# A change to a kernel

A Trainium2 kernel in raw Bass. Each change is traced through the code before it is run; then its result is given, and at the end why.

## The inputs

From the reference program:

~~~python
kernel_name = 'mk_gnn_preln_d1_gnn_r64_4ef14d'
~~~

The reference program's inputs, by name, type and shape:

~~~text
x: float32 [100000, 64]
src: int32 [50000]
dst: int32 [50000]
edge_attr_32: float32 [50000, 32]
L0_gnn_W1: float32 [64, 64]
L0_gnn_b1: float32 [64]
L0_gnn_We1: float32 [32, 64]
L0_gnn_att1: float32 [64]
L0_gnn_bias1: float32 [64]
L0_gnn_W2: float32 [64, 64]
L0_gnn_b2: float32 [64]
L0_gnn_We2: float32 [32, 64]
L0_gnn_att2: float32 [64]
L0_gnn_bias2: float32 [64]
~~~

## The kernel

This version passes the check below. Parts that the changes do not touch are left out, as marked.

~~~python
from contextlib import ExitStack
import concourse.bass as bass
# ... lines 3 to 8 stand in the diff
P = 128
T = 8
D = 64
DE = 32
W = D + DE
NEG_SLOPE = 0.2
EPS = 1e-5
# ... lines 16 to 18 left out
LN_STEPS = 19
SM_STEPS = 7
AG_STEPS = 11
AT_STEPS = 4
def gnn_kernel(nc, x, src, dst, ea, W1, b1, We1, att1, bias1, W2, b2, We2, att2, bias2, out):
# ... lines 24 to 26 left out
    U = C // T
# ... lines 28 to 33 left out
    F = T * D
# ... lines 35 to 43 left out
    with ExitStack() as ctx:
        def sb(name, shape, dt=F32):
            return ctx.enter_context(nc.sbuf_tensor(name, shape, dt))
# ... lines 47 to 67 left out
        iota_p = sb("iota_p", [P, 1])
# ... lines 69 to 77 left out
        w2d = sb("w2d", [P, P])
        w12 = sb("w12", [P, P])
# ... lines 80 to 82 left out
        vecs = sb("vecs", [P, 4])
        vsum = sb("vsum", [P, 1])
        vrep = sb("vrep", [P, P])
        zb = sb("zb", [P, 2])
# ... lines 87 to 94 stand in the diff
        LA = sb("LA", [P, 2, T, DE])
        ST = sb("ST", [P, 2, W, T])
        H1 = sb("H1", [P, 2, T, D])
        ZE = sb("ZE", [P, 2, F])
        TD = sb("TD", [P, 2, 2, F])
        OD = sb("OD", [P, 2, 2 * T, D])
        EL = sb("EL", [P, 2, F])
# ... lines 102 to 108 stand in the diff
        nmr = sb("nmr", [P, 2, 4 * T])
        htd = sb("htd", [P, 2, F])
        hts = sb("hts", [P, 2, F])
        mz = sb("mz", [P, 4, F])
        V = sb("V", [P, W, T])
        RM = sb("RM", [P, W, T])
        h1t = sb("h1t", [P, F])
        tmpf = sb("tmpf", [P, 2, T, D])
        fin = sb("fin", [P, 4, T])
        pT = [ps(f"pT{i}", [P, F]) for i in range(2)]
        pM = ps("pM", [P, F])
        pS = ps("pS", [P, F])
        pY = ps("pY", [P, 2, F])
        pZ = ps("pZ", [P, F])
# ... lines 123 to 129 left out
        xh = sb("xh", [P, D])
        hh = sb("hh", [P, D])
# ... lines 132 to 141 left out
        fixv = sb("fixv", [P, 2, D])
        fixt = sb("fixt", [D, P])
        zfix = sb("zfix", [P, D])
        tailc = sb("tailc", [P, D])
# ... lines 146 to 152 stand in the diff
        names = {}
        class Sems:
# ... lines 155 to 169 left out
        def known(k, n):
            return not isinstance(k, int) or k >= n
# ... lines 172 to 177 left out
        def wait(eng, signal, value, went_on):
            eng.wait_ge(signal, value)
            if not isinstance(value, int):
                eng.sem_inc(went_on, 1)
        block = ctx.enter_context(nc.Block())
        @block.sync
        def _(sp):
            wait(sp, s["pads_set"], 1, s["sp_went_on"])
# ... lines 186 to 200 left out
            for g in range(2):
                q = slice(g * D, (g + 1) * D)
                sp.dma_start(w1d[q, q], W1).then_inc(s["weights_in"], 16)
                sp.dma_start(w2d[q, q], W2).then_inc(s["weights_in"], 16)
                for l, (we_l, att_l) in enumerate(((We1, att1), (We2, att2))):
                    sp.dma_start(attp[q, l, g:g + 1], att_l.rearrange("(p c) -> p c", c=1)).then_inc(s["weights_in"], 16)
# ... lines 207 to 213 stand in the diff
            def load_unit(k, r):
# ... lines 215 to 221 stand in the diff
                                 ).then_inc(s[f"dense_in{r}"], 16)
                    sp.dma_start(X[0:TAILP, r, 3 * T:4 * T, :], x[n0 + DB:N, :].rearrange("(p t) d -> p t d", p=TAILP)
                                 ).then_inc(s[f"dense_in{r}"], 16)
                else:
                    for b in range(2):
                        sp.dma_start(X[:, r, (2 + b) * T:(3 + b) * T, :],
                                     x[bass.ds(n0 + b * DB, DB), :].rearrange("(p t) d -> p t d", p=P)
                                     ).then_inc(s[f"dense_in{r}"], 16)
                if not known(k, 2):
                    wait(sp, s["ea_padded"], 32, s["sp_went_on"])
                else:
                    wait(sp, s["ea_turned"], k - 1, s["sp_went_on"])
                    wait(sp, s["attr_step"], (k - 1) * AT_STEPS, s["sp_went_on"])
                sp.dma_start(EA[:, r, :, :].rearrange("p t f -> p (t f)"),
                             ea_cols[:, bass.ds(k * (T * DE), T * DE)]).then_inc(s[f"ea_in{r}"], 16)
            def turn(k, r):
                if not isinstance(k, int) or k + 1 < U:
                    load_unit(k + 1, 1 - r)
                if not isinstance(k, int) or k < U:
                    wait(sp, s[f"gathered{r}"], gathered(k, r), s["sp_went_on"])
                    sp.dma_start(xd_all[bass.ds(k * P, P), :],
                                 X[:, r, T:2 * T, :].rearrange("p t d -> p (t d)")).then_inc(s[f"xd_saved{r}"], 16)
                    wait(sp, s["el_ready"], k + 1, s["sp_went_on"])
                    sp.dma_start(el_all[bass.ds(k * P, P), :], EL[:, r, :]).then_inc(s[f"el_saved{r}"], 16)
                    wait(sp, s["z_dense_ready"], k + 1, s["sp_went_on"])
# ... lines 247 to 313 left out
            for r in range(2):
                wait(sp, s[f"out_dense_saved{r}"], 32 * ((U + 1 - r) // 2), s["sp_went_on"])
                wait(sp, s[f"state2_saved{r}"], 16 * ((U + 1 - r) // 2), s["sp_went_on"])
            wait(sp, s["out_fixed"], 16, s["sp_went_on"])
        @block.gpsimd
        def _(pool):
            pool.memset(ident[:, :], 0.0).then_inc(s["ident_zero"], 1)
            wait(pool, s["ident_zero"], 1, s["pool_went_on"])
# ... lines 322 to 332 left out
                                        in_offset=None, bounds_check=limit, oob_is_err=False).then_inc(signal, 16)
# ... lines 334 to 340 stand in the diff
                wait(pool, s["gidx_ready"], k + 1, s["pool_went_on"])
                for t in range(2 * T):
                    gather(X[:, r, t, :], x, gidx[:, r, t:t + 1], s[f"gathered{r}"])
            wait(pool, s["gat_i_ready"], 2, s["pool_went_on"])
            turns(pool, 0, 3, U, turn)
            for r in range(2):
                wait(pool, s[f"state_saved{r}"], 16 * ((U + 1 - r) // 2), s["pool_went_on"])
            wait(pool, s["head_idx"], 1, s["pool_went_on"])
            gather(HB[:, :], st_all, smi[:, 0:1], s["head_in"])
            gather(xh[:, :], x, smi[:, 1:2], s["head_in"])
            for r in range(2):
                wait(pool, s[f"z_dense_saved{r}"], 32 * ((U + 1 - r) // 2), s["pool_went_on"])
                wait(pool, s[f"z_edge_saved{r}"], 16 * ((U + 1 - r) // 2), s["pool_went_on"])
            wait(pool, s["zfix_ready"], 1, s["pool_went_on"])
            scatter(z_all, smi[:, 3:4], zfix[:, :], s["z_patched"], U * P * T - 1)
            scatter(z_tab, smi[:, 2:3], zfix[:, :], s["z_fixed"], N - 1)
            wait(pool, s["z_fixed"], 16, s["pool_went_on"])
            gather(tailc[:, :], z_tab, smi[:, 4:5], s["tail_in"])
            gather(zh[:, :], z_tab, smi[:, 1:2], s["zh_in"])
            def turn2(k, r):
                u = (U - 1) - k
                if known(k, 2):
                    wait(pool, s[f"z_scattered{r}"], scattered(k - 2, r), s["pool_went_on"])
# ... lines 364 to 404 left out
        def link(eng, name, ins, also=None, n=1):
            links[name] = links.get(name, 0) + 1
            ins.then_inc(s[name], 1)
            eng.wait_ge(s[name], links[name])
            if also is not None:
                eng.sem_inc(also, n)
        links = {}
        def bc(ap, n):
            return ap.unsqueeze(2).to_broadcast([P, ap.shape[1], n])
        def weave(*chains):
            chains = list(chains)
            while chains:
                for c in list(chains):
                    if next(c, "end") == "end":
                        chains.remove(c)
        def softmax_logits(dve, k, q, n):
# ... lines 421 to 426 left out
            base = n * SM_STEPS
# ... lines 428 to 430 left out
            dve.wait_ge(step, base + 1)
            dve.tensor_tensor(dx[0], m_all[:, a], far[:, a], ALU.add).then_inc(step, 1)
            dve.tensor_tensor(dx[1], L, m, ALU.subtract).then_inc(step, 1)
            dve.tensor_tensor(mx8[:, :], m, Ls, ALU.max).then_inc(step, 1)
            yield
            dve.wait_ge(step, base + 4)
            dve.tensor_tensor(dx[0], dx[0], m, ALU.subtract).then_inc(step, 1)
# ... lines 438 to 444 stand in the diff
            base = n * AG_STEPS
# ... lines 446 to 452 stand in the diff
            dve.wait_ge(step, base + 2)
            dve.scalar_tensor_tensor(out=V[:, 0:D, 0], in0=prev, scalar=EX[:, q, 0:1], in1=V[:, 0:D, 0],
                                     op0=ALU.mult, op1=ALU.add).then_inc(step, 1)
            dve.tensor_tensor(fin[:, 0, :], den_all[:, b], ex[2], ALU.mult).then_inc(step, 1)
            yield
            dve.wait_ge(step, base + 4)
            dve.wait_ge(s["decay_ready"], n + 1)
            before_state()
            dve.tensor_tensor_scan(acc.rearrange("p f t -> p (f t)"), RM[:, 0:D, :].rearrange("p f t -> p (f t)"),
                                   V[:, 0:D, :].rearrange("p f t -> p (f t)"), 0.0, ALU.mult, ALU.add
                                   ).then_inc(step, 1)
            dve.tensor_tensor(fin[:, 0, :], fin[:, 0, :], ex[3], ALU.add).then_inc(step, 1)
            yield
            dve.wait_ge(step, base + 6)
            dve.reciprocal(fin[:, 1, :], fin[:, 0, :]).then_inc(step, 1)
            yield
            dve.wait_ge(step, base + 7)
            dve.tensor_tensor(fin[:, 2, :], ex[2], fin[:, 1, :], ALU.mult).then_inc(step, 1)
            dve.tensor_tensor(fin[:, 3, :], ex[3], fin[:, 1, :], ALU.mult).then_inc(step, 1)
            yield
# ... lines 473 to 479 stand in the diff
        def _(dve):
# ... lines 481 to 504 left out
            link(dve, "setup", dve.tensor_copy(dext[:, 1:C + 1], dst_i[:, :]))
            link(dve, "setup", dve.tensor_copy(dext[:, 0:1], edge_i[:, 0:1]))
            link(dve, "setup", dve.tensor_copy(dext[:, C + 1:C + 2], edge_i[:, 1:2]))
            link(dve, "setup", dve.tensor_copy(gat_i[:, :, 0, :], src_i[:, :].rearrange("p (u t) -> p u t", t=T)))
            link(dve, "setup", dve.tensor_scalar(gat_i[:, :, 1, :], dext[:, 1:C + 1].rearrange("p (u t) -> p u t", t=T),
                              float(N - 1), None, ALU.min), s["gat_i_ready"], 2)
            link(dve, "setup", dve.tensor_tensor(same[:, 0:C], dext[:, 1:C + 1], dext[:, 0:C], ALU.is_equal))
            link(dve, "setup", dve.tensor_tensor(notlast[:, :], dext[:, 1:C + 1], dext[:, 2:C + 2], ALU.is_equal))
            link(dve, "setup", dve.tensor_scalar(eq0[:, :], dext[:, 1:C + 1], dext[:, 1:2], None, ALU.is_equal))
            link(dve, "setup", dve.tensor_copy(sm[:, 0:1], same[:, 0:1]))
            link(dve, "setup", dve.tensor_copy(sm[:, 1:2], eq0[:, C - 1:C]))
            link(dve, "setup", dve.tensor_scalar(lastm[:, :], notlast[:, :], -1.0, 1.0, ALU.mult, ALU.add))
            link(dve, "setup", dve.memset(same[:, 0:1], 0.0))
            link(dve, "setup", dve.tensor_scalar(far[:, :], same[:, 0:C], 1.0, -FAR, ALU.subtract, ALU.mult))
            link(dve, "setup", dve.tensor_scalar(tmpc[:, :], same[:, 1:C + 1], -1.0, 1.0, ALU.mult, ALU.add))
            link(dve, "setup", dve.tensor_scalar(tmpd[:, :], eq0[:, :], sm[:, 0:1], None, ALU.mult))
            link(dve, "setup", dve.tensor_tensor_scan(cnt[:, :], same[:, 0:C], ones[:, 0:1].to_broadcast([P, C]), 0.0,
                                                      ALU.mult, ALU.add))
            link(dve, "setup", dve.reciprocal(rcnt[:, :], cnt[:, :]))
            link(dve, "setup", dve.tensor_scalar(tmpd[:, :], tmpd[:, :], -1.0, 1.0, ALU.mult, ALU.add))
            link(dve, "setup", dve.tensor_tensor(hend[:, :], eq0[:, :], tmpc[:, :], ALU.mult))
            link(dve, "setup", dve.tensor_tensor(tmpd[:, :], tmpd[:, :], lastm[:, :], ALU.mult))
            link(dve, "setup", dve.scalar_tensor_tensor(out=tmpd[:, :], in0=dext[:, 1:C + 1], scalar=SKIP,
                                                        in1=tmpd[:, :], op0=ALU.subtract, op1=ALU.mult))
            link(dve, "setup", dve.tensor_scalar(sca_i[:, :], tmpd[:, :], SKIP, None, ALU.add))
            dve.wait_ge(s["iotas"], 2)
            link(dve, "setup", dve.tensor_tensor(tmpc[:, :], hend[:, :], iota_c[:, :], ALU.mult))
            link(dve, "setup", dve.tensor_reduce(sm[:, 2:3], tmpc[:, :], AX_X, ALU.add))
            link(dve, "setup", dve.tensor_tensor(tmpc[:, :], hend[:, :], lastm[:, :], ALU.mult))
            link(dve, "setup", dve.tensor_reduce(sm[:, 3:4], tmpc[:, :], AX_X, ALU.add))
            link(dve, "setup", dve.tensor_copy(smi[:, 5:6], sm[:, 2:3]))
            link(dve, "setup", dve.tensor_scalar(smi[:, 0:1], smi[:, 5:6], 3, None, ALU.logical_shift_right))
            link(dve, "setup", dve.tensor_copy(sm[:, 4:5], smi[:, 0:1]))
            link(dve, "setup", dve.scalar_tensor_tensor(out=sm[:, 5:6], in0=sm[:, 4:5], scalar=-float(T),
                                                        in1=sm[:, 2:3], op0=ALU.mult, op1=ALU.add))
            link(dve, "setup", dve.tensor_scalar(mask8[:, :], iota_c[:, 0:T], sm[:, 5:6], None, ALU.is_equal))
            link(dve, "setup", dve.scalar_tensor_tensor(out=sm[:, 6:7], in0=sm[:, 4:5], scalar=float(P),
                                                        in1=iota_p[:, :], op0=ALU.mult, op1=ALU.add))
            link(dve, "setup", dve.tensor_copy(smi[:, 0:1], sm[:, 6:7]))
            link(dve, "setup", dve.scalar_tensor_tensor(out=sm[:, 7:8], in0=sm[:, 6:7], scalar=float(T), in1=sm[:, 5:6],
                                     op0=ALU.mult, op1=ALU.add))
            link(dve, "setup", dve.tensor_tensor(sm[:, 8:9], sm[:, 3:4], sm[:, 0:1], ALU.mult))
            link(dve, "setup", dve.scalar_tensor_tensor(out=sm[:, 9:10], in0=dext[:, 1:2], scalar=SKIP,
                                                        in1=sm[:, 8:9], op0=ALU.subtract, op1=ALU.mult))
            link(dve, "setup", dve.tensor_scalar(smi[:, 2:3], sm[:, 9:10], SKIP, None, ALU.add))
            link(dve, "setup", dve.scalar_tensor_tensor(out=sm[:, 9:10], in0=sm[:, 7:8], scalar=SKIP,
                                                        in1=sm[:, 8:9], op0=ALU.subtract, op1=ALU.mult))
            link(dve, "setup", dve.tensor_scalar(smi[:, 3:4], sm[:, 9:10], SKIP, None, ALU.add))
            link(dve, "setup", dve.tensor_scalar(smi[:, 1:2], dext[:, 1:2], float(N - 1), None, ALU.min))
            link(dve, "setup", dve.tensor_scalar(smi[:, 4:5], dext[:, C:C + 1], float(N - 1), None, ALU.min))
            link(dve, "setup", dve.tensor_tensor(sm[:, 10:11], sm[:, 0:1], sm[:, 1:2], ALU.mult))
            link(dve, "setup", dve.tensor_scalar(sm[:, 11:12], sm[:, 10:11], 1.0, -FAR, ALU.subtract, ALU.mult))
            link(dve, "setup", dve.tensor_scalar(sm[:, 12:13], sm[:, 0:1], 1.0, -FAR, ALU.subtract, ALU.mult), s["head_idx"], 1)
# ... lines 558 to 564 left out
            link(dve, "setup", dve.tensor_scalar(zb[:, 0:1], vecs[:, 0:1], 2.0, None, ALU.mult))
            link(dve, "setup", dve.tensor_tensor(cb[:, :], rows[:, 0, :], rows[:, 1, :], ALU.add))
            link(dve, "setup", dve.tensor_tensor(vsum[:, :], vecs[:, 0:1], vecs[:, 1:2], ALU.add))
            link(dve, "setup", dve.tensor_scalar(vrep[:, :], ones[:, :], vsum[:, 0:1], None, ALU.mult), s["weights_made"], 1)
            dve.wait_ge(s["w1_turned"], 1)
# ... lines 570 to 577 stand in the diff
                base = k * AT_STEPS
                Va = V[:, D:W, :]
                dve.wait_ge(s[f"ea_in{r}"], dma_uses(k, r))
                dve.tensor_copy(Va.rearrange("p f t -> p t f"), EA[:, r, :, :]).then_inc(step, 1)
                yield
                dve.wait_ge(step, base + 1)
                dve.scalar_tensor_tensor(out=V[:, D:W, 0], in0=ST[:, 1 - r, D:W, T - 1],
                                         scalar=same[:, bass.ds(k * T, 1)], in1=V[:, D:W, 0],
                                         op0=ALU.mult, op1=ALU.add).then_inc(step, 1)
                yield
                dve.wait_ge(step, base + 2)
                dve.wait_ge(s["mask_spread"], k + 1)
                if known(k, 2):
                    dve.wait_ge(s[f"state_saved{r}"], dma_uses(k - 2, r))
                dve.tensor_tensor_scan(ST[:, r, D:W, :].rearrange("p f t -> p (f t)"),
                                       RM[:, D:W, :].rearrange("p f t -> p (f t)"),
                                       Va.rearrange("p f t -> p (f t)"), 0.0, ALU.mult, ALU.add).then_inc(step, 1)
                yield
                dve.wait_ge(step, base + 3)
                if known(k, 2):
                    dve.wait_ge(s["ea_turned"], k - 1)
# ... lines 599 to 635 stand in the diff
                yield
                dve.wait_ge(step, base + 3)
                dve.scalar_tensor_tensor(out=t[3], in0=t[1], scalar=0.25, in1=t[1],
                                         op0=ALU.mult, op1=ALU.mult).then_inc(step, 1)
                dve.tensor_scalar(t[4], t[2], 1.0 / D, EPS, ALU.mult, ALU.add).then_inc(step, 1)
                dve.tensor_scalar(mean, t[0], 0.5, None, ALU.mult).then_inc(step, 1)
                yield
                dve.wait_ge(step, base + 6)
                dve.tensor_tensor(t[5], t[3], t[4], ALU.add).then_inc(step, 1)
                yield
                dve.wait_ge(step, base + 7)
                dve.tensor_scalar(t[6].bitcast(I32), t[5].bitcast(I32), 1, None,
                                  ALU.logical_shift_right).then_inc(step, 1)
                yield
                dve.wait_ge(step, base + 8)
                dve.tensor_scalar(rs.bitcast(I32), t[6].bitcast(I32), -1.0, RSQRT_MAGIC,
                                  ALU.mult, ALU.add).then_inc(step, 1)
                yield
                n = 9
                for _ in range(3):
                    dve.wait_ge(step, base + n)
                    dve.scalar_tensor_tensor(out=t[0], in0=rs, scalar=-0.5, in1=rs,
                                             op0=ALU.mult, op1=ALU.mult).then_inc(step, 1)
                    yield
                    dve.wait_ge(step, base + n + 1)
                    dve.tensor_tensor(t[1], t[0], t[5], ALU.mult).then_inc(step, 1)
                    yield
                    dve.wait_ge(step, base + n + 2)
                    dve.scalar_tensor_tensor(out=rs, in0=t[1], scalar=1.5, in1=rs,
                                             op0=ALU.add, op1=ALU.mult).then_inc(step, 1)
# ... lines 666 to 672 stand in the diff
            def edge_rows(k, r):
                if known(k, 2):
                    dve.wait_ge(s["hd_turned"], k - 1)
                for side in range(2):
# ... lines 677 to 691 stand in the diff
                    dve.wait_ge(s[f"out_dense_saved{r}"], dma_uses(k - 2, r, 32))
# ... lines 693 to 728 stand in the diff
                    weave(mean1(k - 1, 1 - r))
# ... lines 730 to 750 left out
            def seam(layer, rT):
# ... lines 752 to 780 left out
                if layer == 0:
                    for a, b in ((D, W), (W + 1, W + 2)):
                        link(dve, "seam", dve.scalar_tensor_tensor(out=HS[:, a:b], in0=CS[:, a:b], scalar=sm[:, 0:1],
# ... lines 784 to 812 stand in the diff
                    dve.wait_ge(s["zh_in"], 16)
# ... lines 814 to 817 left out
                link(dve, "seam", dve.tensor_tensor(sm[:, 17:18], sm[:, 16:17], sm[:, 15:16], ALU.subtract))
# ... lines 819 to 825 left out
                link(dve, "seam", dve.tensor_scalar(fixv[:, 0, :], HS[:, 0:D], sm[:, 19:20], None, ALU.mult))
                link(dve, "seam", dve.scalar_tensor_tensor(out=fixv[:, 1, :], in0=node[:, :], scalar=sm[:, 20:21],
                                                           in1=fixv[:, 0, :], op0=ALU.mult, op1=ALU.add))
# ... lines 829 to 835 stand in the diff
                u = (U - 1) - k
                a = bass.ds(u * T, T)
                base = k * (T + 1)
# ... lines 839 to 843 left out
                for n, t in enumerate(reversed(range(T))):
                    prev = ZB[:, r, t + 1, :] if t + 1 < T else (ZB[:, 1 - r, 0, :] if known(k, 1) else tailc[:, :])
                    wait(dve, s["back_step"], base + n + 1, s["dve_went_on"])
# ... lines 847 to 849 left out
                wait(dve, s["back_step"], base + T + 1, s["dve_went_on"])
                dve.sem_inc(s["zd_ready"], 1)
            turns(dve, 0, 3, U, turn2)
# ... lines 853 to 876 stand in the diff
                act.wait_ge(s["soft_step"], n * SM_STEPS + SM_STEPS)
                act.activation(EX[:, q, :], DX[:, q, :], ACT.Exp).then_inc(s["exps_ready"], 1)
                act.wait_ge(s["exps_ready"], n + 1)
                if known(n, 1):
                    act.wait_ge(s["agg_step"], (n - 1) * AG_STEPS + 5)
                act.activation(RM[:, 0:D, 1:T], EX[:, q, 1:T].unsqueeze(1).to_broadcast([P, D, T - 1]),
                               ACT.Copy).then_inc(s["decay_ready"], 1)
# ... lines 884 to 891 left out
            def mask(k):
                if known(k, 1):
                    act.wait_ge(s["attr_step"], (k - 1) * AT_STEPS + 3)
                act.activation(RM[:, D:W, 1:T],
                               same[:, bass.ds(k * T + 1, T - 1)].unsqueeze(1).to_broadcast([P, DE, T - 1]),
                               ACT.Copy).then_inc(s["mask_spread"], 1)
            def dense_rows(k, r, b):
                if b == 0:
                    act.wait_ge(s["stats_step"], k * LN_STEPS + LN_STEPS)
                    if known(k, 2):
                        act.wait_ge(s["dense1_turned"], k - 1)
                for t in range(b * T, (b + 1) * T):
                    c = slice(2 * T + t, 2 * T + t + 1)
                    last = act.activation(HD[:, r, t, :], X[:, r, 2 * T + t, :], ACT.Relu,
# ... lines 906 to 923 stand in the diff
                for b in range(2):
# ... lines 925 to 927 left out
                    act.activation(htd[:, b, :], pT[1 - b][:, :], ACT.Copy).then_inc(s[f"dense{b}_out"], 1)
                act.wait_ge(s["z_dense_made"], k + 1)
                if known(k, 2):
                    act.wait_ge(s[f"z_dense_saved{r}"], dma_uses(k - 2, r, 32))
# ... lines 932 to 939 stand in the diff
                    act.wait_ge(s["z_edge_made"], k)
                act.activation(h1t[:, :], pT[1][:, :], ACT.Copy).then_inc(s["h1t_ready"], 1)
# ... lines 942 to 944 left out
                act.activation(ZE[:, r, :], pZ[:, :], ACT.Copy).then_inc(s["z_edge_ready"], 1)
            act.wait_ge(s["consts_ready"], 1)
# ... lines 947 to 982 left out
        def _(pe):
            def turned(to, tile, signal):
                for j in range(F // P):
                    last = pe.transpose(to[:, j * P:(j + 1) * P], tile[:, j * P:(j + 1) * P], ident[:, :])
                last.then_inc(signal, 1)
            def flat(ap):
                return ap.rearrange("p t d -> p (t d)")
            def logits(n, q, layer):
                for i, ready in enumerate(("mz_m", "mz_s")):
# ... lines 992 to 994 left out
                    for j in range(T // 2):
                        c = q * 2 * T + i * T + 2 * j
                        for h in range(2):
                            last = pe.matmul(pL[:, c:c + 2], mz[:, 2 * i + h, j * P:(j + 1) * P], attr[:, layer, h, :],
                                             start=(h == 0), stop=(h == 1))
                last.then_inc(s["logits_ready"], 1)
# ... lines 1001 to 1016 stand in the diff
                pe.wait_ge(s["attr_step"], k * AT_STEPS + AT_STEPS)
                pe.wait_ge(s["hs_out"], k + 1)
                for i, tile in enumerate((EA, LA)):
                    tile = flat(tile[:, r, :, :])
                    for j in range(2):
                        last = pe.transpose(pT[0][:, (2 * i + j) * P:(2 * i + j + 1) * P],
                                            tile[:, j * P:(j + 1) * P], ident[:, :])
                last.then_inc(s["ea_turned"], 1)
# ... lines 1025 to 1030 left out
                for j in range(T // 2):
                    last = pe.matmul(pM[:, j * P:(j + 1) * P], we[:, 0, j % 2, :],
                                     EL[:, r, j // 2 * P:(j // 2 + 1) * P], start=False, stop=True,
                                     skip_group_check=True)
                last.then_inc(s["rows_m"], 1)
# ... lines 1036 to 1038 left out
                for j in range(T // 2):
                    last = pe.matmul(pS[:, j * P:(j + 1) * P], we[:, 0, j % 2, :],
                                     EL[:, r, (2 + j // 2) * P:(3 + j // 2) * P], start=False,
                                     stop=True, skip_group_check=True)
                last.then_inc(s["rows_s"], 1)
                pe.wait_ge(s["dense0_normed"], k + 1)
                turned(pT[1], flat(HD[:, r, 0:T, :]), s["dense0_turned"])
                logits(k, r, 0)
                pe.wait_ge(s["dense_normed"], k + 1)
                turned(pT[0], flat(HD[:, r, T:2 * T, :]), s["dense1_turned"])
                if known(k, 1):
                    pe.wait_ge(s["z_dense_ready"], k)
# ... lines 1051 to 1058 stand in the diff
                if turns_ahead:
                    pe.wait_ge(s["dense0_out"], k + 2)
                turned(pT[1], flat(H1[:, r, :, :]), s["h1_turned"])
                pe.wait_ge(s["h1t_ready"], k + 1)
# ... lines 1063 to 1070 stand in the diff
                    unit(k, r)
                if known(k, 1):
                    edges(k - 1, 1 - r, not isinstance(k, int) or k < U)
# ... lines 1074 to 1076 left out
            def seam(layer):
                pe.wait_ge(s["tails_ready"], layer + 1)
                for i, c in enumerate((14, 11, 10)):
                    last = pe.transpose(pS[0:1, i * P:(i + 1) * P], sm[:, c:c + 1], ident[:, :])
                last.then_inc(s["rows_turned"], 1)
                pe.transpose(pT[0][0:W + 2, 0:P], TS[:, :], ident[:, :]).then_inc(s["tails_turned"], 1)
# ... lines 1083 to 1090 left out
                pe.transpose(pS[:, 3 * P:3 * P + 1], row[:, 1, 0:P], ident[0:1, 0:1]).then_inc(s["carries_turned"], 1)
# ... lines 1092 to 1102 left out
                for h in range(2):
                    last = pe.matmul(pL[:, 4 * T:4 * T + 1], srz[:, h, :], attr[0:D, layer, h, 0:1],
# ... lines 1105 to 1112 left out
            def turn3(k, r):
# ... lines 1114 to 1118 left out
                for j in range(T // 2):
# ... lines 1120 to 1122 left out
                    last = pe.matmul(pM[:, c], we[:, 1, j % 2, :], EL[:, r, j // 2 * P:(j // 2 + 1) * P],
# ... lines 1124 to 1126 left out
                for j in range(T // 2):
                    c = slice(j * P, (j + 1) * P)
                    pe.matmul(pS[:, c], zd[:, c], ident2[:, :], start=True, stop=False)
                    last = pe.matmul(pS[:, c], we[:, 1, j % 2, :], EL[:, r, (2 + j // 2) * P:(3 + j // 2) * P],
# ... lines 1131 to 1153 left out
~~~

## The check

Each version is built for the chip and then run in the instruction-level simulator with its race detector on. The run must end, and the outputs must be finite and agree with the reference within bounds. A version can fail by a data race, a semaphore race, a deadlock, NaN or inf, wrong values, a read of memory that it has not written, or a refusal by the build. The simulator fills memory that was never written with NaN and refuses most reads of bytes that still belong to an earlier tile.

## Change 1, to the kernel above

~~~diff
--- before.py
+++ after.py
@@ -3,6 +3,7 @@
 from concourse import mybir
 F32 = mybir.dt.float32
 I32 = mybir.dt.int32
+BF16 = mybir.dt.bfloat16
 ALU = mybir.AluOpType
 ACT = mybir.ActivationFunctionType
 AX_X = mybir.AxisListType.X
@@ -87,8 +88,12 @@
         rows = sb("rows", [P, 2, D])
         cb = sb("cb", [P, D])
         ones = sb("ones", [P, P])
+        ones_h = sb("ones_h", [P, P], BF16)
+        cb3 = sb("cb3", [P, F], BF16)
+        part = sb("part", [P, 3, D], BF16)
+        rest = sb("rest", [P, 3, D])
+        third = sb("third", [P, 3])
         X = sb("X", [P, 2, 4 * T, D])
-        XC = sb("XC", [P, 2, 2 * T, D])
         H = sb("H", [P, 2, 2 * T, D])
         HD = sb("HD", [P, 2, 2 * T, D])
         EA = sb("EA", [P, 2, T, DE])
@@ -102,7 +107,7 @@
         DX = sb("DX", [P, 2, 4 * T])
         EX = sb("EX", [P, 2, 4 * T])
         stats = sb("stats", [P, 4 * T, 6])
-        lnb = sb("lnb", [P, 2, 8, 2 * T])
+        lnb = sb("lnb", [P, 8, 4 * T])
         meanb = sb("meanb", [P, 2, 4 * T])
         mx8 = sb("mx8", [P, T])
         rstd = sb("rstd", [P, 2, 4 * T])
@@ -146,7 +151,6 @@
         ZS = sb("ZS", [P, 2, T, D])
         ZD = sb("ZD", [P, 2, T, D])
         XR = sb("XR", [P, 2, T, D])
-        XRC = sb("XRC", [P, 2, T, D])
         OE = sb("OE", [P, 2, T, D])
         ZL = sb("ZL", [P, 2, T, D])
         ZB = sb("ZB", [P, 2, T, D])
@@ -207,7 +211,7 @@
                     for v in range(2):
                         q2 = slice(v * D + g * DE, v * D + (g + 1) * DE)
                         sp.dma_start(we[q2, l, v, q], we_l).then_inc(s["weights_in"], 16)
-                for c, v in enumerate((b1, bias1, b2)):
+                for c, v in enumerate((b1, bias1, bias2)):
                     sp.dma_start(vecs[q, c:c + 1], v.rearrange("(p c) -> p c", c=1)).then_inc(s["weights_in"], 16)
             for c, v in enumerate((b2, bias2)):
                 sp.dma_start(rows[:, c, :], v.rearrange("(p c) -> p c", p=1).to_broadcast([P, D])).then_inc(s["weights_in"], 16)
@@ -215,7 +219,7 @@
                 if known(k, 2):
                     wait(sp, s["dense_stats"], k - 1, s["sp_went_on"])
                     wait(sp, s["dense_normed"], k - 1, s["sp_went_on"])
-                    wait(sp, s["xc_ready"], k - 1, s["sp_went_on"])
+                    wait(sp, s["out_dense_done"], k - 1, s["sp_went_on"])
                 n0 = k * (2 * DB)
                 if isinstance(k, int) and k == U - 1:
                     sp.dma_start(X[:, r, 2 * T:3 * T, :], x[n0:n0 + DB, :].rearrange("(p t) d -> p t d", p=P)
@@ -334,7 +338,7 @@
             def turn(k, r):
                 if known(k, 2):
                     wait(pool, s["stats_read"], k - 1, s["pool_went_on"])
-                    wait(pool, s["edges_step"], (k - 1) * 6, s["pool_went_on"])
+                    wait(pool, s["edges_step"], (k - 1) * 4, s["pool_went_on"])
                     wait(pool, s[f"xd_saved{r}"], dma_uses(k - 2, r), s["pool_went_on"])
                 pool.tensor_copy(gidx[:, r, :], gat_i[:, bass.ds(k, 1), :, :].rearrange("p u s t -> p (u s t)")
                                  ).then_inc(s["gidx_ready"], 1)
@@ -438,7 +442,7 @@
             dve.tensor_tensor(dx[2], m, mx8[:, :], ALU.subtract).then_inc(step, 1)
             dve.tensor_tensor(dx[3], Ls, mx8[:, :], ALU.subtract).then_inc(step, 1)
             yield
-        def aggregate(dve, k, q, n, hs, hd, before_state):
+        def aggregate(dve, k, q, n, hs, hd, relu, before_state):
             b = bass.ds(k * T + 1, T)
             ex = [EX[:, q, i * T:(i + 1) * T] for i in range(4)]
             step = s["agg_step"]
@@ -446,7 +450,12 @@
             acc = ST[:, q, 0:D, :]
             prev = ST[:, 1 - q, 0:D, T - 1]
             dve.wait_ge(s["exps_ready"], n + 1)
-            dve.tensor_tensor(V[:, 0:D, :].rearrange("p f t -> p t f"), hs, bc(ex[1], D), ALU.mult).then_inc(step, 1)
+            if relu:
+                dve.scalar_tensor_tensor(out=V[:, 0:D, :].rearrange("p f t -> p t f"), in0=hs, scalar=0.0,
+                                         in1=bc(ex[1], D), op0=ALU.max, op1=ALU.mult).then_inc(step, 1)
+            else:
+                dve.tensor_tensor(V[:, 0:D, :].rearrange("p f t -> p t f"), hs, bc(ex[1], D), ALU.mult
+                                  ).then_inc(step, 1)
             dve.tensor_tensor_scan(den_all[:, b], ex[0], ex[1], den_all[:, bass.ds(k * T, 1)],
                                    ALU.mult, ALU.add).then_inc(step, 1)
             yield
@@ -473,7 +482,11 @@
             dve.wait_ge(step, base + 9)
             dve.tensor_tensor(tmpf[:, 0, :, :], acc.rearrange("p f t -> p t f"), bc(fin[:, 2, :], D),
                               ALU.mult).then_inc(step, 1)
-            dve.tensor_tensor(tmpf[:, 1, :, :], hd, bc(fin[:, 3, :], D), ALU.mult).then_inc(step, 1)
+            if relu:
+                dve.scalar_tensor_tensor(out=tmpf[:, 1, :, :], in0=hd, scalar=0.0, in1=bc(fin[:, 3, :], D),
+                                         op0=ALU.max, op1=ALU.mult).then_inc(step, 1)
+            else:
+                dve.tensor_tensor(tmpf[:, 1, :, :], hd, bc(fin[:, 3, :], D), ALU.mult).then_inc(step, 1)
             yield
             dve.wait_ge(step, base + 11)
         @block.vector
@@ -570,8 +583,20 @@
             link(dve, "setup", dve.tensor_copy(w1t[:, :], pT[0][:, 0:P]), s["w1t_ready"], 1)
             dve.wait_ge(s["w12_made"], 1)
             link(dve, "setup", dve.tensor_copy(w12[:, :], pT[1][:, 0:P]))
-            link(dve, "setup", dve.tensor_scalar(zb[:, 1:2], pM[:, 0:1], vecs[:, 2:3], 2.0, ALU.add, ALU.mult))
-            link(dve, "setup", dve.tensor_tensor(cb[:, :], cb[:, :], pS[:, 0:D], ALU.add), s["consts_ready"], 1)
+            link(dve, "setup", dve.tensor_scalar(zb[:, 1:2], vecs[:, 2:3], -2.0, None, ALU.mult))
+            link(dve, "setup", dve.tensor_tensor(cb[:, :], cb[:, :], pS[:, 0:D], ALU.add))
+            for i in range(3):
+                left = cb[:, :] if i == 0 else rest[:, i - 1, :]
+                link(dve, "setup", dve.tensor_copy(part[:, i, :], left))
+                link(dve, "setup", dve.tensor_tensor(rest[:, i, :], left, part[:, i, :], ALU.subtract))
+                link(dve, "setup", dve.tensor_scalar(third[:, i:i + 1], iota_p[:, :], float(i), None, ALU.is_equal))
+                link(dve, "setup", dve.tensor_scalar(part[:, i, :], part[:, i, :], third[:, i:i + 1], None, ALU.mult))
+            link(dve, "setup", dve.tensor_tensor(part[:, 0, :], part[:, 0, :], part[:, 1, :], ALU.add))
+            link(dve, "setup", dve.tensor_tensor(part[:, 0, :], part[:, 0, :], part[:, 2, :], ALU.add))
+            link(dve, "setup", dve.tensor_copy(ones_h[:, :], ones[:, :]))
+            link(dve, "setup", dve.tensor_copy(cb3[:, :].rearrange("p (a d) -> p a d", d=D),
+                                               part[:, 0, :].unsqueeze(1).to_broadcast([P, T, D])),
+                 s["consts_ready"], 1)
             dve.wait_ge(s["consts_ready"], 1)
             def edge_attrs(k, r):
                 step = s["attr_step"]
@@ -599,37 +624,23 @@
                 dve.tensor_tensor(LA[:, r, :, :], ST[:, r, D:W, :].rearrange("p f t -> p t f"),
                                   bc(rcnt[:, bass.ds(k * T, T)], DE), ALU.mult).then_inc(step, 1)
                 yield
-            def edge_stats(k, r):
+            def row_stats(k, r):
                 dve.wait_ge(s[f"gathered{r}"], gathered(k, r))
                 for t in range(2 * T):
                     last = dve.bn_stats(stats[:, t, :], X[:, r, t, :])
                 last.then_inc(s["stats_read"], 1)
-                dve.wait_ge(s["stats_read"], k + 1)
-            def dense_stats(k, r):
                 dve.wait_ge(s[f"dense_in{r}"], dma_uses(k, r, 32))
                 for t in range(2 * T, 4 * T):
                     last = dve.bn_stats(stats[:, t, :], X[:, r, t, :])
-                    if t + 1 < 4 * T:
-                        yield
                 last.then_inc(s["dense_stats"], 1)
-                yield
-            def dense_out_terms(k, r):
-                if known(k, 2):
-                    dve.wait_ge(s["out_dense_done"], k - 1)
-                for b in range(2):
-                    c = slice(b * T, (b + 1) * T)
-                    last = dve.tensor_tensor(XC[:, r, c, :], X[:, r, (2 + b) * T:(3 + b) * T, :],
-                                             cb[:, :].unsqueeze(1).to_broadcast([P, T, D]), ALU.add)
-                    if b == 0:
-                        yield
-                last.then_inc(s["xc_ready"], 1)
-                yield
-            def norm_chain(k, r, tiles, step, buf):
+                dve.wait_ge(s["dense_stats"], k + 1)
+            def norm_chain(k, r):
                 base = k * LN_STEPS
-                me, ve, mo, vo = (stats[:, tiles, c] for c in (1, 2, 4, 5))
-                t = [lnb[:, buf, i, :] for i in range(7)]
-                rs = rstd[:, r, tiles]
-                mean = meanb[:, r, tiles]
+                step = s["stats_step"]
+                me, ve, mo, vo = (stats[:, :, c] for c in (1, 2, 4, 5))
+                t = [lnb[:, i, :] for i in range(7)]
+                rs = rstd[:, r, :]
+                mean = meanb[:, r, :]
                 dve.tensor_tensor(t[0], me, mo, ALU.add).then_inc(step, 1)
                 dve.tensor_tensor(t[1], me, mo, ALU.subtract).then_inc(step, 1)
                 dve.tensor_tensor(t[2], ve, vo, ALU.add).then_inc(step, 1)
@@ -666,7 +677,7 @@
                     yield
                     n += 3
                 dve.wait_ge(step, base + n)
-                dve.scalar_tensor_tensor(out=nmr[:, r, tiles], in0=mean, scalar=-1.0,
+                dve.scalar_tensor_tensor(out=nmr[:, r, :], in0=mean, scalar=-1.0,
                                          in1=rs, op0=ALU.mult, op1=ALU.mult).then_inc(step, 1)
                 assert n + 1 == LN_STEPS
                 yield
@@ -677,15 +688,12 @@
                     c = slice(side * T, (side + 1) * T)
                     h = H[:, r, c, :]
                     step = s["edges_step"]
-                    base = k * 6 + side * 3
+                    base = k * 4 + side * 2
                     dve.tensor_tensor(h, X[:, r, c, :], bc(meanb[:, r, c], D), ALU.subtract).then_inc(step, 1)
                     yield
                     dve.wait_ge(step, base + 1)
                     dve.tensor_tensor(h, h, bc(rstd[:, r, c], D), ALU.mult).then_inc(step, 1)
                     yield
-                    dve.wait_ge(step, base + 2)
-                    dve.tensor_scalar(h, h, 0.0, None, ALU.max).then_inc(step, 1)
-                    yield
             def out_dense(k, r):
                 dve.wait_ge(s["z_dense_ready"], k + 1)
                 if known(k, 2):
@@ -693,36 +701,32 @@
                 for b in range(2):
                     c = slice(b * T, (b + 1) * T)
                     last = dve.tensor_tensor(OD[:, r, c, :].rearrange("p t d -> p (t d)"),
-                                             XC[:, r, c, :].rearrange("p t d -> p (t d)"), TD[:, r, b, :], ALU.add)
+                                             X[:, r, (2 + b) * T:(3 + b) * T, :].rearrange("p t d -> p (t d)"),
+                                             TD[:, r, b, :], ALU.add)
                     if b == 0:
                         yield
                 last.then_inc(s["out_dense_done"], 1)
                 yield
             def mean1(k, r):
-                yield from aggregate(dve, k, r, k, H[:, r, 0:T, :], H[:, r, T:2 * T, :], lambda: None)
+                yield from aggregate(dve, k, r, k, H[:, r, 0:T, :], H[:, r, T:2 * T, :], True, lambda: None)
                 if known(k, 2):
                     dve.wait_ge(s["h1_turned"], k - 1)
                 dve.tensor_tensor(H1[:, r, :, :], tmpf[:, 0, :, :], tmpf[:, 1, :, :], ALU.add
                                   ).then_inc(s["h1_ready"], 1)
                 yield
-            def last_softmax(k, r):
-                if known(k, 1):
+            def last_unit(k, r):
+                if known(k, 1):
+                    yield from out_dense(k - 1, 1 - r)
                     yield from softmax_logits(dve, k - 1, 1 - r, k - 1)
-            def dense_ends(k, r):
-                yield from dense_out_terms(k, r)
-                if known(k, 1):
-                    yield from out_dense(k - 1, 1 - r)
             def turn(k, r):
                 if not isinstance(k, int) or k < U:
-                    edge_stats(k, r)
-                    weave(norm_chain(k, r, slice(0, 2 * T), s["edge_stats_step"], 1), dense_stats(k, r))
-                    dve.wait_ge(s["dense_stats"], k + 1)
-                    dve.wait_ge(s["edge_stats_step"], k * LN_STEPS + LN_STEPS)
-                    weave(norm_chain(k, r, slice(2 * T, 4 * T), s["stats_step"], 0), edge_rows(k, r),
-                          last_softmax(k, r))
-                    weave(edge_attrs(k, r), dense_ends(k, r))
+                    row_stats(k, r)
+                    weave(norm_chain(k, r), edge_attrs(k, r), last_unit(k, r))
+                    dve.wait_ge(s["stats_step"], k * LN_STEPS + LN_STEPS)
                     if known(k, 1):
-                        weave(mean1(k - 1, 1 - r))
+                        weave(edge_rows(k, r), mean1(k - 1, 1 - r))
+                    else:
+                        weave(edge_rows(k, r))
                 else:
                     weave(softmax_logits(dve, k - 1, 1 - r, k - 1))
                     weave(out_dense(k - 1, 1 - r))
@@ -784,29 +788,29 @@
                                                                    in1=HS[:, a:b], op0=ALU.mult, op1=ALU.add))
                     link(dve, "seam", dve.reciprocal(sm[:, 21:22], HS[:, W + 1:W + 2]))
                     link(dve, "seam", dve.tensor_scalar(loopm[:, :], HS[:, D:W], sm[:, 21:22], None, ALU.mult))
-                    mean = lnb[:, 0, 0, 0:1]
+                    mean = lnb[:, 0, 0:1]
                     link(dve, "seam", dve.bn_stats(stats[:, 0, :], xh[:, :]))
-                    link(dve, "seam", dve.tensor_tensor(lnb[:, 0, 0, 0:1], stats[:, 0, 1:2], stats[:, 0, 4:5], ALU.add))
-                    link(dve, "seam", dve.tensor_tensor(lnb[:, 0, 1, 0:1], stats[:, 0, 1:2], stats[:, 0, 4:5], ALU.subtract))
-                    link(dve, "seam", dve.tensor_tensor(lnb[:, 0, 2, 0:1], stats[:, 0, 2:3], stats[:, 0, 5:6], ALU.add))
-                    link(dve, "seam", dve.scalar_tensor_tensor(out=lnb[:, 0, 3, 0:1], in0=lnb[:, 0, 1, 0:1], scalar=0.25, in1=lnb[:, 0, 1, 0:1],
+                    link(dve, "seam", dve.tensor_tensor(lnb[:, 0, 0:1], stats[:, 0, 1:2], stats[:, 0, 4:5], ALU.add))
+                    link(dve, "seam", dve.tensor_tensor(lnb[:, 1, 0:1], stats[:, 0, 1:2], stats[:, 0, 4:5], ALU.subtract))
+                    link(dve, "seam", dve.tensor_tensor(lnb[:, 2, 0:1], stats[:, 0, 2:3], stats[:, 0, 5:6], ALU.add))
+                    link(dve, "seam", dve.scalar_tensor_tensor(out=lnb[:, 3, 0:1], in0=lnb[:, 1, 0:1], scalar=0.25, in1=lnb[:, 1, 0:1],
                                              op0=ALU.mult, op1=ALU.mult))
-                    link(dve, "seam", dve.tensor_scalar(lnb[:, 0, 4, 0:1], lnb[:, 0, 2, 0:1], 1.0 / D, EPS, ALU.mult, ALU.add))
-                    link(dve, "seam", dve.tensor_scalar(lnb[:, 0, 7, 0:1], mean, 0.5, None, ALU.mult))
-                    v = lnb[:, 0, 5, 0:1]
-                    y = lnb[:, 0, 6, 0:1]
-                    link(dve, "seam", dve.tensor_tensor(v, lnb[:, 0, 3, 0:1], lnb[:, 0, 4, 0:1], ALU.add))
+                    link(dve, "seam", dve.tensor_scalar(lnb[:, 4, 0:1], lnb[:, 2, 0:1], 1.0 / D, EPS, ALU.mult, ALU.add))
+                    link(dve, "seam", dve.tensor_scalar(lnb[:, 7, 0:1], mean, 0.5, None, ALU.mult))
+                    v = lnb[:, 5, 0:1]
+                    y = lnb[:, 6, 0:1]
+                    link(dve, "seam", dve.tensor_tensor(v, lnb[:, 3, 0:1], lnb[:, 4, 0:1], ALU.add))
                     link(dve, "seam", dve.tensor_scalar(y.bitcast(I32), v.bitcast(I32), 1, None,
                                                         ALU.logical_shift_right))
                     link(dve, "seam", dve.tensor_scalar(y.bitcast(I32), y.bitcast(I32), -1.0, RSQRT_MAGIC,
                                                         ALU.mult, ALU.add))
                     for _ in range(3):
-                        link(dve, "seam", dve.scalar_tensor_tensor(out=lnb[:, 0, 0, 0:1], in0=y, scalar=-0.5, in1=y,
+                        link(dve, "seam", dve.scalar_tensor_tensor(out=lnb[:, 0, 0:1], in0=y, scalar=-0.5, in1=y,
                                                                    op0=ALU.mult, op1=ALU.mult))
-                        link(dve, "seam", dve.tensor_tensor(lnb[:, 0, 1, 0:1], lnb[:, 0, 0, 0:1], v, ALU.mult))
-                        link(dve, "seam", dve.scalar_tensor_tensor(out=y, in0=lnb[:, 0, 1, 0:1], scalar=1.5, in1=y,
+                        link(dve, "seam", dve.tensor_tensor(lnb[:, 1, 0:1], lnb[:, 0, 0:1], v, ALU.mult))
+                        link(dve, "seam", dve.scalar_tensor_tensor(out=y, in0=lnb[:, 1, 0:1], scalar=1.5, in1=y,
                                                                    op0=ALU.add, op1=ALU.mult))
-                    link(dve, "seam", dve.tensor_scalar(hh[:, :], xh[:, :], lnb[:, 0, 7, 0:1], y, ALU.subtract, ALU.mult))
+                    link(dve, "seam", dve.tensor_scalar(hh[:, :], xh[:, :], lnb[:, 7, 0:1], y, ALU.subtract, ALU.mult))
                     link(dve, "seam", dve.tensor_scalar(hh[:, :], hh[:, :], 0.0, None, ALU.max))
                 node = hh if layer == 0 else zh
                 if layer == 1:
@@ -829,7 +833,7 @@
             seam(0, 0)
             dve.sem_inc(s["fixv_ready"], 1)
             dve.wait_ge(s["zfix_made"], 1)
-            link(dve, "seam", dve.tensor_copy(zfix[:, :], pM[:, 0:D]), s["zfix_ready"], 1)
+            link(dve, "seam", dve.tensor_tensor(zfix[:, :], pM[:, 0:D], cb[:, :], ALU.add), s["zfix_ready"], 1)
             link(dve, "seam", dve.memset(m_all[:, 0:1], FAR))
             dve.wait_ge(s["tail_in"], 16)
             def turn2(k, r):
@@ -853,24 +857,21 @@
             def turn3(k, r):
                 n = k + U
                 dve.wait_ge(s[f"dst2_in{r}"], dma_uses(k, r, 48))
-                dve.tensor_tensor(XRC[:, r, :, :], XR[:, r, :, :], cb[:, :].unsqueeze(1).to_broadcast([P, T, D]),
-                                  ALU.add).then_inc(s["xrc_ready"], 1)
                 weave(softmax_logits(dve, k, r, n))
                 def before_state():
                     if known(k, 2):
                         dve.wait_ge(s[f"state2_saved{r}"], dma_uses(k - 2, r))
-                weave(aggregate(dve, k, r, n, ZS[:, r, :, :], ZD[:, r, :, :], before_state))
+                weave(aggregate(dve, k, r, n, ZS[:, r, :, :], ZD[:, r, :, :], False, before_state))
                 dve.tensor_tensor(tmpf[:, 0, :, :], tmpf[:, 0, :, :], tmpf[:, 1, :, :], ALU.add
                                   ).then_inc(s["mean2_ready"], 1)
                 dve.wait_ge(s["mean2_ready"], k + 1)
                 if known(k, 2):
                     dve.wait_ge(s[f"out_scattered{r}"], scattered(k - 2, r))
-                dve.tensor_tensor(OE[:, r, :, :], tmpf[:, 0, :, :], XRC[:, r, :, :], ALU.add
+                dve.tensor_tensor(OE[:, r, :, :], tmpf[:, 0, :, :], XR[:, r, :, :], ALU.add
                                   ).then_inc(s["agg2_done"], 1)
             turns(dve, 0, 3, U, turn3)
             seam(1, 0)
-            link(dve, "seam", dve.tensor_tensor(zfix[:, :], fixv[:, 1, :], cb[:, :], ALU.add))
-            dve.tensor_tensor(zfix[:, :], zfix[:, :], xh[:, :], ALU.add).then_inc(s["outfix_ready"], 1)
+            dve.tensor_tensor(zfix[:, :], fixv[:, 1, :], xh[:, :], ALU.add).then_inc(s["outfix_ready"], 1)
         @block.scalar
         def _(act):
             def exps(k, q, n):
@@ -906,18 +907,20 @@
                                           bias=nmr[:, r, c], scale=rstd[:, r, c])
                 last.then_inc(s["dense0_normed" if b == 0 else "dense_normed"], 1)
             def unit(k, r):
+                if known(k, 1):
+                    exps(k - 1, 1 - r, k - 1)
                 for b, nm in enumerate(("hs", "hd")):
                     act.wait_ge(s[f"{nm}_turned"], k + 1)
                     if known(k, 1):
                         act.wait_ge(s["rows_s"], k)
-                    act.activation(hts[:, b, :], pT[b][:, :], ACT.Copy).then_inc(s[f"{nm}_out"], 1)
-                if known(k, 1):
-                    exps(k - 1, 1 - r, k - 1)
+                    act.activation(hts[:, b, :], pT[b][:, :], ACT.Relu).then_inc(s[f"{nm}_out"], 1)
                 act.wait_ge(s["ea_turned"], k + 1)
                 if known(k, 2):
                     act.wait_ge(s[f"el_saved{r}"], dma_uses(k - 2, r))
                     act.wait_ge(s["rows_s"], k - 1)
                 act.activation(EL[:, r, :], pT[0][:, :], ACT.Copy).then_inc(s["el_ready"], 1)
+                if not isinstance(k, int) or k + 1 < U:
+                    mask(k + 1)
                 dense_rows(k, r, 0)
                 leaky_rows(k, 0, "mz_m", "mz_s")
                 dense_rows(k, r, 1)
@@ -932,8 +935,6 @@
                     act.wait_ge(s["out_dense_done"], k - 1)
                 act.activation(TD[:, r, :, :].rearrange("p b f -> p (b f)"), pY[:, :, :].rearrange("p b f -> p (b f)"),
                                ACT.Copy).then_inc(s["z_dense_ready"], 1)
-                if not isinstance(k, int) or k + 1 < U:
-                    mask(k + 1)
             def edges_out(k, r):
                 act.wait_ge(s["h1_turned"], k + 1)
                 if known(k, 1):
@@ -1001,16 +1002,15 @@
             pe.wait_ge(s["weights_made"], 1)
             pe.transpose(pT[0][:, 0:P], w1d[:, :], ident[:, :]).then_inc(s["w1_turned"], 1)
             pe.wait_ge(s["w1t_ready"], 1)
-            pe.matmul(pM[:, 0:1], w2d[:, :], vsum[:, :], start=True, stop=True)
             pe.matmul(pS[:, 0:D], vrep[0:D, :], w2d[0:D, 0:D], start=True, stop=True)
             pe.matmul(pT[1][:, 0:P], w1t[:, :], w2d[:, :], start=True, stop=True).then_inc(s["w12_made"], 1)
             pe.wait_ge(s["consts_ready"], 1)
             def unit(k, r):
-                pe.wait_ge(s["edges_step"], k * 6 + 3)
+                pe.wait_ge(s["edges_step"], k * 4 + 2)
                 if known(k, 1):
                     pe.wait_ge(s["dense1_out"], k)
                 turned(pT[0], flat(H[:, r, 0:T, :]), s["hs_turned"])
-                pe.wait_ge(s["edges_step"], k * 6 + 6)
+                pe.wait_ge(s["edges_step"], k * 4 + 4)
                 if known(k, 2):
                     pe.wait_ge(s["h1t_ready"], k - 1)
                 turned(pT[1], flat(H[:, r, T:2 * T, :]), s["hd_turned"])
@@ -1051,8 +1051,10 @@
                 for b in range(2):
                     pe.wait_ge(s[f"dense{b}_out"], k + 1)
                     for j in range(T // 2):
-                        last = pe.matmul(pY[:, b, j * P:(j + 1) * P], htd[:, b, j * P:(j + 1) * P], w12[:, :],
-                                         start=True, stop=True)
+                        pe.matmul(pY[:, b, j * P:(j + 1) * P], htd[:, b, j * P:(j + 1) * P], w12[:, :],
+                                  start=(j == 0), stop=True, skip_group_check=True)
+                    last = pe.matmul(pY[:, b, :], ones_h[:, :], cb3[:, :], start=False, stop=True,
+                                     skip_group_check=True)
                 last.then_inc(s["z_dense_made"], 1)
             def edges(k, r, turns_ahead):
                 pe.wait_ge(s["h1_ready"], k + 1)
@@ -1063,8 +1065,9 @@
                 if known(k, 1):
                     pe.wait_ge(s["z_edge_ready"], k)
                 for j in range(T // 2):
-                    last = pe.matmul(pZ[:, j * P:(j + 1) * P], h1t[:, j * P:(j + 1) * P], w12[:, :],
-                                     start=True, stop=True)
+                    pe.matmul(pZ[:, j * P:(j + 1) * P], h1t[:, j * P:(j + 1) * P], w12[:, :],
+                              start=(j == 0), stop=True, skip_group_check=True)
+                last = pe.matmul(pZ[:, :], ones_h[:, :], cb3[:, :], start=False, stop=True, skip_group_check=True)
                 last.then_inc(s["z_edge_made"], 1)
             def turn(k, r):
                 if not isinstance(k, int) or k < U:
~~~

### Trace

1. Hunks in order.
- Names and SBUF: `BF16`; new `ones_h`, `cb3`, `part`, `rest`, `third`; `XC` and `XRC` go; `lnb` becomes `[P, 8, 4 * T]`.
- SP: `vecs` column 2 loads `bias2`; the X reload waits `out_dense_done` instead of `xc_ready`.
- Pool: `edges_step` stride 6 becomes 4.
- `aggregate`: new `relu` flag.
- DVE setup: new `zb[:, 1:2]`, three bf16 parts of `cb`, `cb3`.
- DVE turn: merged `row_stats`, one `norm_chain`, two operations per `edge_rows` side, `out_dense` reads X, new weaving.
- Seam: `lnb` reindexed; `cb` added to layer 0 `zfix`, removed at the end.
- `turn3`: no XRC, `OE` reads XR.
- ACT: `exps` first, Relu into `hts`, `mask` earlier.
- PE: setup `pM` matmul gone, new edge counts, `pY` and `pZ` start once per bank plus a bf16 constant matmul.

2. Space. `XC` frees 8192 bytes per partition and `XRC` 4096. Additions are 256 + 1024 + 384 + 768 + 12 bytes. `lnb` keeps 1024 bytes. Usage shrinks.

3. Algebra. Is the constant counted once everywhere? `cb` = b2 + bias2 + (b1+bias1)W2, so the new z equals true z plus bias2. A logit sums two z rows, an excess of 2·bias2, and `zb[:, 1:2]` = `vecs[:, 2:3]` × -2.0 cancels it. Attention weights sum to one, so the mean carries bias2 once and `OE` adds plain XR. Dense output is X + TD, with `cb` inside TD. The head row gets `cb` in `zfix`, which feeds both z tables, and the last `zfix` adds only `xh`. Consistent. The omitted lines applying `zb` cannot be inspected.

4. Constant operand. For i = 0, `part[:, 0]` = bf16(cb) and `rest[:, 0]` = cb - part, taken before the mask multiply. Then i = 1 takes `rest[:, 0]` and i = 2 takes `rest[:, 1]`. Masks from `iota_p` keep part i on partition i, and the two additions only join values with zeros. `ones_h`.T @ `cb3` sums 128 partitions, so every row becomes hi + mid + low, about 24 bits. `cb` is valid on all partitions because `rows` is broadcast and the `vrep` matmul has 128 output rows. Every write is a `link`, and `consts_ready` follows the last. `iota_p` was already read in setup after `iotas` reached 2. Both matmul operands are bf16, with a 512-column fp32 output, one bank.

5. PSUM bits. Does one start per bank lose data? `pY[:, b, :]` is 2 KiB, one bank. j = 0 with start clears the bank's bits and writes columns 0:128. j = 1, 2, 3 find clear bits and overwrite. The ones matmul finds 512 columns set and adds. The page "PSUM — Partial Sum Buffer" states exactly this clear, overwrite and add behaviour. b = 1 is another bank. `pZ` has the same sequence. Reuse waits `z_dense_ready` ≥ k and `z_edge_ready` ≥ k. The increment sits on the last matmul, and matmuls complete in program order.

6. Statistics. Counts in `norm_chain`: 3, 3, 1, 1, 1 give 9, three rounds give 18, `nmr` gives 19 = `LN_STEPS`. `row_stats` waits `dense_stats` ≥ k+1, posted by the last DVE bn_stats; the first three chain reads follow it. For k = 2, can `rstd[:, 0]` be overwritten while ACT reads unit 0? `load_unit(2)` waits `dense_normed` ≥ 1, and `row_stats` waits `dense_in0` before the chain. That closes it. `lnb` is reused only after `stats_step` reached the full count. Stage indices stop at 7 of 8.

7. Edge rows. Each side posts two: unit 0 gives 2 then 4, unit 1 gives 6 then 8. PE waits k*4+2 and k*4+4. Pool at k = 2 waits 4, the end of unit 0. The in-place multiply waits base+1. H is left before the ReLU, but PE transposes H and ACT applies Relu into `hts`, while `aggregate` applies max 0 to both `hs` and `hd`. The order of transpose and ReLU does not matter. Does DVE read H in `mean1` before its multiply lands? It waits `exps_ready`, whose logits follow `hs_out` and `hd_out`, hence `hd_turned` and `edges_step`. Closed by that chain. Rewriting H for k-2 waits `hd_turned` ≥ k-1.

8. X reuse. `out_dense(k)` is now the last reader of X columns 2T:4T. `load_unit(2)` waits `out_dense_done` ≥ 1, posted for unit 0 in DVE turn 1. That turn needs `dense_in1`, loaded by SP turn 0 beforehand. In a middle trip, load 5 waits for `out_dense(3)` in DVE turn 4, which needs load 4, issued one SP turn earlier. No cycle appears.

9. Deadlock over the reordered queues, at k = 3.
- `edge_attrs(3)` waits `mask_spread` ≥ 4. ACT emits `mask(3)` in unit 2 after EL, and its wait is `attr_step` ≥ 2*4+3, from DVE turn 2.
- `out_dense(2)` waits `z_dense_ready` ≥ 3, from ACT unit 2, which needs DVE turn 2 only; its TD wait is `out_dense_done` ≥ 1.
- `softmax_logits(2)` needs PE unit 2. ACT then begins unit 3 with `exps(2)`, which waits `soft_step`, all before `edge_rows(3)`.
- `mean1(2)`, woven with `edge_rows(3)`, needs `exps(2)`; the exps now precede ACT's `hs_turned` wait, so a blocked DVE cannot withhold the rows ACT wants first.
- `edge_attrs(3)` also waits `state_saved1` for unit 1, whose state ended in DVE turn 2. An SP save after `el_ready` ≥ 4 would need `edge_attrs(3)` itself, impossible before the change too.
- Unit 0 has no previous work and `edge_rows(0)` runs alone. At k = U the branch does softmax, `out_dense`, then `mean1` as before.

10. The mask region. `mask(k+1)` writes `RM[:, D:W, 1:T]` after the attribute scan's third step of unit k; feature scans read `RM[:, 0:D]`. Disjoint. ST `[r]` is written after the `state_saved` wait in `edge_attrs`, ahead of `mean1`.

11. `turn3`. XR is now read late, at `OE`, and `xrc_ready` is no longer posted. Who reloads XR, and on which wait? Those SP lines are left out. A wait on `xrc_ready` would hang, and one on `mean2_ready` would leave the `OE` read racing a reload. One on `agg2_done` is sound. The printed lines show no waiter on `xrc_ready`, so this stays a risk, not a finding.

12. Removed setup read of `pM`: `zb` no longer uses it, and `pS` is covered by `w12_made` on a later matmul. The new `zfix` reads one PSUM input and one SBUF input, legal for VectorE. `cb` remains intact, since the split writes only `part`, `rest` and `third`.

13. Weighing. No printed line yields a fault. The riskiest new access is `out_dense` reading X directly, closed by `wait(sp, s["out_dense_done"], k - 1, ...)`. The unseen XR reload wait is the main remaining doubt, hang or race. The forecast is a pass.

Verdict before the run: it passes the check (chance of passing: 80 in 100).

### Result

The version passed the check.

## Why change 1 passed

A near version deadlocked:

~~~text
DeadlockException: Deadlock detected!
simulate(): machine quiescent with 11 timeline(s) still parked — deadlock:
  Core 0: DVE waits for ACT, ACT waits for PE, PE waits for DVE.
  The program has branches, so an instruction said to be still to come may never run.
  Core 0: DVE is stuck at I-1922 (TensorScalarPtr, kernel.py:454): exps_ready (Sem178) is 0 and must be >= 1. ACT I-3676 (Activation, kernel.py:879) would add 1, but comes 4 instructions after I-3670, where ACT is stuck; 9 more instructions would add to it.
[cut]
~~~

From that version to this one:

~~~diff
--- before.py
+++ after.py
@@ -908,4 +908,6 @@
                 last.then_inc(s["dense0_normed" if b == 0 else "dense_normed"], 1)
             def unit(k, r):
+                if known(k, 1):
+                    exps(k - 1, 1 - r, k - 1)
                 for b, nm in enumerate(("hs", "hd")):
                     act.wait_ge(s[f"{nm}_turned"], k + 1)
@@ -913,6 +915,4 @@
                         act.wait_ge(s["rows_s"], k)
                     act.activation(hts[:, b, :], pT[b][:, :], ACT.Relu).then_inc(s[f"{nm}_out"], 1)
-                if known(k, 1):
-                    exps(k - 1, 1 - r, k - 1)
                 act.wait_ge(s["ea_turned"], k + 1)
                 if known(k, 2):
~~~

The tightest place is `weave(edge_rows(k, r), mean1(k - 1, 1 - r))` on DVE's in-order queue. At k = 1, `edge_rows` issues one subtraction, taking `edges_step` from 4 to 5. `mean1(0)` then waits `exps_ready` ≥ 1 before the multiply that would make it 6. PE waits `k * 4 + 2` = 6 before posting `hs_turned` = 2.

In the near version ACT waited for `hs_turned` ≥ 2 before `exps(0)`. That closes the message's cycle: DVE waits for ACT, ACT for PE, PE for DVE. DVE stands at I-1922 with `exps_ready` at 0, and I-3676, which would add 1, comes four instructions after I-3670, where ACT is stuck. The printed part of the message does not show the semaphores of the other two waits; from the code they are likely `hs_turned` and `edges_step`.

Here `exps(k - 1, 1 - r, k - 1)` opens ACT's `unit`. It waits `soft_step` ≥ 7 at k = 1, posted by `softmax_logits` in the preceding weave. Its logits come from PE's unit 0. So `exps_ready` rises without any transposed row of unit 1, and DVE goes on to the multiply.

The deciding rule comes from the code and the message: a wait must not stand ahead, on its own queue, of an instruction its producer needs.

The trace in hindsight. The forecast was right. Step 9 decided it: "the exps now precede ACT's `hs_turned` wait". It omits the count that makes this necessary, `edges_step` at 5 against PE's 6, and step 13 ranks the X read as riskiest instead.



Steps 3 and 11 leave the uses of `zb` and the XR reload to omitted lines, and step 9 guesses about the SP save. The pass settles these for the simulator: the outputs agree within bounds, no hang on `xrc_ready` occurs and no XR race is reported. It settles nothing about a chip.

To carry over. When a change weaves a consumer of another engine's result between the steps that feed a third engine, count the semaphore at the first blocked wait and check that the producer's queue reaches its increment without needing the later steps.
